# A change to a kernel

A Trainium2 kernel in raw Bass. Each change is traced through the code before it is run; then its result is given, and at the end why.

## The inputs

From the reference program:

~~~python
kernel_name = 'mk_flamingo_gated_d2_seqx_r8_9a86ac'
~~~

The reference program's inputs, by name, type and shape:

~~~text
x: float32 [4, 256, 256]
ctx_512: float32 [4, 256, 64]
g_xattn: float32 [2]
g_ffn: float32 [2]
L0_xattn_W0: float32 [8, 64, 32]
L0_xattn_a_self0: float32 [8, 32]
L0_xattn_a_neigh0: float32 [8, 32]
L0_xattn_b0: float32 [8, 32]
L0_xattn_W1: float32 [8, 256, 32]
L0_xattn_a_self1: float32 [8, 32]
L0_xattn_a_neigh1: float32 [8, 32]
L0_xattn_b1: float32 [8, 32]
L0_ffn_gate_w: float32 [704, 256]
L0_ffn_up_w: float32 [704, 256]
L0_ffn_down_w: float32 [256, 704]
L0_ffn_gate_s: float32 [704]
L0_ffn_up_s: float32 [704]
L0_ffn_down_s: float32 [256]
L1_xattn_Wq: float32 [64, 64]
L1_xattn_Wk: float32 [64, 64]
L1_xattn_gamma_raw: float32 []
L1_ffn_gate_w: float32 [8, 256]
L1_ffn_w1: float32 [8, 512, 256]
L1_ffn_w2: float32 [8, 256, 512]
L1_ffn_w3: float32 [8, 512, 256]
~~~

## The kernel

This version passes the check below. Parts that the changes do not touch are left out, as marked.

~~~python
from contextlib import ExitStack
import concourse.bass as bass
from concourse import mybir
F32, I32, U32, BF16 = mybir.dt.float32, mybir.dt.int32, mybir.dt.uint32, mybir.dt.bfloat16
ALU = mybir.AluOpType
ACT = mybir.ActivationFunctionType
AX = mybir.AxisListType
P = 128
B, N, C = 4, 256, 256
T = B * N // P
D = 64
H, FO = 8, 32
# ... lines 13 to 28 left out
HT = T // 2
# ... lines 30 to 40 left out
def build(nc, x_in, ctxT_in, g_xattn, g_ffn, gamma, w0_in, w0T_in, b0_in, w1_in, w1T_in, a_in, b1_in,
# ... lines 42 to 44 left out
    f_dram = [nc.dram_tensor(f"graph_rows{b}", [N, C], F32, kind="Internal").ap() for b in range(B)]
    ctx = ExitStack()
    with ctx:
# ... lines 48 to 51 left out
        PS = ctx.enter_context(nc.psum_tensor("PS", [P, 8, 512], F32))
# ... lines 53 to 55 left out
        before = sb("before", [P, P])
# ... lines 57 to 90 left out
        hot = e1[:, 2 * 1024:3 * 1024].bitcast(BF16).rearrange("p (t c) -> p t c", t=T)
        hotT = e1[:, 3 * 1024:4 * 1024].bitcast(BF16).rearrange("p (b m c) -> p b m c", b=B, m=2)
        feat = e2[:, 2 * 1024:4 * 1024].rearrange("p (t c) -> p t c", t=T)
        picked = e3[:, 2 * 1024:4 * 1024].rearrange("p (t c) -> p t c", t=T)
# ... lines 95 to 97 left out
        gix = sb("gix", [P, T], U32)
# ... lines 99 to 110 left out
        mix = wbuf[0:D, 0, 256:256 + D]
# ... lines 112 to 120 left out
        guess = sb("guess", [P, T])
# ... lines 122 to 134 left out
        lead = sb("lead", [P, T])
# ... lines 136 to 141 left out
        flag = sb("flag", [P, 3], I32)
# ... lines 143 to 210 left out
        dve_done = sem("dve_done")
        act_done = sem("act_done")
        pool_done = sem("pool_done")
        pool_passed = sem("pool_passed")
# ... lines 215 to 219 left out
        sim_copied = sem("sim_copied")
# ... lines 221 to 237 left out
        hotT_done = sem("hotT_done")
# ... lines 239 to 242 left out
        index_ready = sem("index_ready")
        h0_done = sem("h0_done")
        h0_exp = sem("h0_exp")
        h0_ready = sem("h0_ready")
        feat_done = sem("feat_done")
        feat_exp = sem("feat_exp")
        token_ready = sem("token_ready")
        feat_stored = [sem(f"feat_stored{b}") for b in range(B)]
        row_picked = [sem(f"row_picked{t}") for t in range(T)]
        x_squared = sem("x_squared")
        norms_ready = sem("norms_ready")
        lead_ready = sem("lead_ready")
        graph_over = sem("graph_over")
        bad_counted = sem("bad_counted")
        flag_ready = sem("flag_ready")
        general = sem("general")
        xn_ready = sem("xn_ready")
        xnT_done = sem("xnT_done")
        xnT_copied = sem("xnT_copied")
        ffn_g_done = sem("ffn_g_done")
        ffn_u_done = sem("ffn_u_done")
        ffn_silu = sem("ffn_silu")
        ffn_h_ready = sem("ffn_h_ready")
        down_done = sem("down_done")
        down_read = sem("down_read")
        rows_stored = sem("rows_stored")
        out_stored = sem("out_stored")
        scores_done = sem("scores_done")
        scores_read = sem("scores_read")
        d_ready = sem("d_ready")
        ek_ready = sem("ek_ready")
        onehots_ready = sem("onehots_ready")
        count_done = sem("count_done")
        rank_done = sem("rank_done")
        rh_ready = sem("rh_ready")
        ph_ready = sem("ph_ready")
        eoff_ready = sem("eoff_ready")
        blocks_ready = sem("blocks_ready")
        list_done = sem("list_done")
        list_ready = sem("list_ready")
        coef_ready = sem("coef_ready")
        gidx_set = sem("gidx_set")
        gathered = [sem(f"gathered{q}") for q in range(2)]
        xgT_done = sem("xgT_done")
        xgT_copied = sem("xgT_copied")
        up1_done = sem("up1_done")
        up3_done = sem("up3_done")
        silu_ready = sem("silu_ready")
        gated = sem("gated")
        hhT_done = sem("hhT_done")
        hhT_copied = sem("hhT_copied")
        y_done = sem("y_done")
        y_scaled = sem("y_scaled")
        sidx_set = sem("sidx_set")
        scattered = [sem(f"scattered{q}") for q in range(2)]
        CONSTS = 20
        HIDDEN_BANK = FEAT_BANK = (6, 4)
        SIM_BANK = (2, 3, 6, 7)
        FLAG_BANK, FLAG_AT = 1, 64
        FFN_TURN_BANK = 6
        WARM_UP = 14
# ... lines 304 to 311 stand in the diff
                    ("kept", 0), ("ffn_up", 1, 2), ("ffn_up", 1, 3), ("ffn_up", 1, 4),
                    ("ffn_up", 1, 5), ("turn_moe", 0), ("router", 0), ("ffn_down", 1), ("lost", 1), ("ffn_down", 2),
# ... lines 314 to 332 stand in the diff
                     ("ffn_up", 1, 2), ("attn_out", 0), ("moe_stats", 0), ("ffn_up", 1, 3), ("norm_moe", 0), ("ffn_up", 1, 4),
                     ("ffn_up", 1, 5), ("choices", 0), ("keep", 1),
# ... lines 335 to 341 stand in the diff
        LN = order(DVE_ORDER, ("norm_var", "attn_stats", "moe_stats"))
        XT = order(PE_ORDER, ("turn_ffn", "turn_moe"))
        HEAD_STEPS = 12
        PRE_STEPS, MID_STEPS, POST_STEPS = 8, 7, 6
        BATCH_STEPS = PRE_STEPS + MID_STEPS + POST_STEPS + 2 * H * HEAD_STEPS
        def pairs_in_use(engine):
            engine.wait_ge(blocks_ready, 1)
            return engine.value_load(blocks[0:1, 1:2], min_val=0, max_val=OVER // 2)
        block = ctx.enter_context(nc.Block())
        @block.sync
        def _(sp):
            xv = x_in.rearrange("(t p) c -> p t c", p=P)
            sp.dma_start(ctxT[:, :], ctxT_in).then_inc(ctx_loaded, 16)
            sp.dma_start(w0x[:, 0:H * FO], w0_in).then_inc(ctx_loaded, 16)
            sp.dma_start(x[:, 0:HT, :], xv[:, 0:HT, :]).then_inc(x_loaded[0], 16)
            sp.dma_start(w1x[:, :, 0:H * FO], w1_in.rearrange("(k p) n -> p k n", p=P)).then_inc(w1_loaded, 16)
            sp.dma_start(b1[:, :], rows(b1_in)).then_inc(w1_loaded, 16)
            sp.dma_start(x[:, HT:T, :], xv[:, HT:T, :]).then_inc(x_loaded[1], 16)
            sp.wait_ge(x_loaded[1], 16)
            for w, src in ((gw, gw_in), (uw, uw_in)):
                sp.dma_start(w[:, :, :], src.rearrange("(k p) n -> p k n", p=P)).then_inc(ffn_loaded, 16)
            for v, src in ((gs, gs_in), (us, us_in)):
                sp.dma_start(v[:, :], src).then_inc(ffn_loaded, 16)
            def load_expert(e):
                for w, src in ((e1, e1_in), (e3, e3_in), (e2, e2_in)):
                    sp.dma_start(w[:, e * 1024:(e + 1) * 1024], src[e]).then_inc(experts_loaded, 16)
            def load_down():
                sp.dma_start(dw[:, 0:FULL, :], dw_in[0:FULL * P, :].rearrange("(k p) n -> p k n", p=P))\
                  .then_inc(ffn_loaded, 16)
                sp.dma_start(dw[P - TAIL:P, FULL, :], dw_in[FULL * P:INTER, :]).then_inc(ffn_loaded, 16)
                sp.dma_start(dsr[:, :], rows(ds_in)).then_inc(ffn_loaded, 16)
            for b in range(B):
                if b == 2:
                    load_down()
                sp.wait_ge(token_ready, b + 1)
                sp.dma_start(f_dram[b].rearrange("(t p) c -> p t c", p=P),
                             feat[:, 2 * b:2 * b + 2, :]).then_inc(feat_stored[b], 16)
            sp.dma_start(rg[:, :, :], rg_in.rearrange("(k p) n -> p k n", p=P)).then_inc(router_loaded, 16)
            sp.wait_ge(graph_over, HT)
            for e in range(2):
                load_expert(e)
            sp.wait_ge(graph_over, T)
            for e in (2, 3, 4, 7):
                load_expert(e)
            for p, (t, n) in enumerate(PARTS):
                if p == 1:
                    sp.wait_ge(down_done, len(PARTS))
                    load_expert(5)
                    load_expert(6)
                sp.wait_ge(x3_ready, p + 1)
                sp.dma_start(out.rearrange("(t p) c -> p t c", p=P)[:, t:t + n, :],
# ... lines 393 to 397 left out
            sp.wait_ge(rows_stored, 16 * len(PARTS))
        @block.gpsimd
        def _(pool):
            done = [0]
            def own(ins):
                done[0] += 1
                ins.then_inc(pool_done, 1)
                pool.wait_ge(pool_done, done[0])
            pool.memset(ones[:, :], 1.0).then_inc(ones_ready, 1)
            pool.memset(nhalf[:, :], -0.5).then_inc(consts, 1)
            pool.memset(one8[:, :], 1.0).then_inc(consts, 1)
            own(pool.memset(ident[:, :], 0.0))
            pool.affine_select(out=ident[:, :], in_=ident[:, :], compare_op=ALU.not_equal, fill=1.0,
                               base=0, pattern=[[-1, P]], channel_multiplier=1).then_inc(consts, 1)
            own(pool.memset(before[:, :], 1.0))
            pool.affine_select(out=before[:, :], in_=before[:, :], compare_op=ALU.is_gt, fill=0.0,
                               base=0, pattern=[[1, P]], channel_multiplier=-1).then_inc(consts, 1)
            own(pool.memset(first_row[:, :], 0.0))
            pool.memset(first_row[0:1, :], 1.0).then_inc(consts, 1)
            small = dict(allow_small_or_imprecise_dtypes=True)
            pool.iota(iota_p[:, :], [[1, P]], base=0, channel_multiplier=0, **small).then_inc(consts, 1)
            pool.iota(iota_e[:, :], [[1, E]], base=0, channel_multiplier=0, **small).then_inc(consts, 1)
            pool.iota(iota_q[:, :], [[P, E]], base=0, channel_multiplier=0, **small).then_inc(consts, 1)
            pool.iota(iota_w[:, :], [[-2 * P, E]], base=(FIRST - 2) * P, channel_multiplier=0, **small)\
                .then_inc(consts, 1)
            pool.iota(iota_b[:, :], [[1, NL]], base=0, channel_multiplier=0, **small).then_inc(consts, 1)
            own(pool.memset(same_e[:, :, :], 1.0))
            pool.memset(same_e[:, :, 0], 0.0).then_inc(consts, 1)
            pool.iota(token[:, 0, :], [[0, 2], [1, T]], base=1, channel_multiplier=0, **small).then_inc(consts, 1)
            pool.iota(token[:, 1, :], [[0, 2 * T]], base=0, channel_multiplier=1, **small).then_inc(consts, 1)
            pool.memset(zc[:, 0:2 * C], 0.0).then_inc(consts, 1)
            pool.memset(dw[0:P - TAIL, FULL, :], 0.0).then_inc(consts, 1)
            pool.memset(hT[0:P - TAIL, FULL, :], 0.0).then_inc(consts, 1)
            pool.wait_ge(consts, 3)
            pool.tensor_copy(ident16[:, :], ident[:, :]).then_inc(consts, 1)
            pool.memset(half_power[:, :], 0.5).then_inc(consts, 1)
            pool.memset(norms[:, :], 0.0).then_inc(consts, 1)
            own(pool.iota(node[:, :], [[P, 2]], base=0, channel_multiplier=1, **small))
            pool.tensor_copy(node16[:, :], node[:, :]).then_inc(consts, 1)
            pool.wait_ge(consts, CONSTS)
            bound = pool.to_reg(B * N - 1)
            last_node = pool.to_reg(N - 1)
            def deviations(name, i):
                n = LN[name, i]
                first, tiles = (PARTS[i][0] % HT, PARTS[i][1]) if name in ("attn_stats", "moe_stats") else (0, HT)
                pool.wait_ge(var_ready, n + 1)
                pool.tensor_tensor(rstd[:, first:first + tiles], veps[:, first:first + tiles],
                                   nhalf[:, 0:tiles], ALU.pow).then_inc(rstd_ready, 1)
            def spread(h):
                cols = slice(h * HT, (h + 1) * HT)
# ... lines 448 to 463 stand in the diff
                elif name == "spread":
                    spread(*at)
                elif name == "gather_rows":
                    gather_rows(*at)
            def gather(j, ids):
                q = j % 2
                pool.sem_inc(pool_passed)
                pool.indirect_dma_start(
                    out=xg[q], out_offset=None, in_=xn3_dram, in_offset=bass.IndirectOffsetOnAxis(ap=ids, axis=0),
                    bounds_check=bound, oob_is_err=False).then_inc(gathered[q], 16)
            def scatter(j, ids):
                q = j % 2
                pool.wait_ge(y_scaled, j + 1)
                pool.sem_inc(pool_passed)
                pool.indirect_dma_start(
                    out=out, out_offset=bass.IndirectOffsetOnAxis(ap=ids, axis=0), in_=yv[q], in_offset=None,
                    bounds_check=bound, oob_is_err=False, compute_op=ALU.add).then_inc(scattered[q], 16)
            def column(j):
                return idsu[:, j:j + 1]
            def gather_over(o, q):
                pool.tensor_copy(gidx[q][:, :], idsu[:, bass.ds(o + FIRST, 1)]).then_inc(gidx_set, 1)
                pool.wait_ge(gidx_set, o + 1)
                pool.sem_inc(pool_passed)
                pool.indirect_dma_start(
                    out=xg[q], out_offset=None, in_=xn3_dram,
                    in_offset=bass.IndirectOffsetOnAxis(ap=gidx[q][:, 0:1], axis=0),
                    bounds_check=bound, oob_is_err=False).then_inc(gathered[q], 16)
            def scatter_over(o, q):
                pool.tensor_copy(sidx[q][:, :], idsu[:, bass.ds(o + FIRST, 1)]).then_inc(sidx_set, 1)
                pool.wait_ge(sidx_set, o + 1)
                pool.wait_ge(y_scaled, o + (FIRST + 1))
                pool.sem_inc(pool_passed)
                pool.indirect_dma_start(
                    out=out, out_offset=bass.IndirectOffsetOnAxis(ap=sidx[q][:, 0:1], axis=0),
                    in_=yv[q], in_offset=None,
                    bounds_check=bound, oob_is_err=False, compute_op=ALU.add).then_inc(scattered[q], 16)
            pool.wait_ge(list_ready, 1)
            pool.wait_ge(rows_stored, 16 * len(PARTS))
            pool.wait_ge(out_stored, 16 * len(PARTS))
            gather(0, column(0))
            gather(1, column(1))
            for j in range(FIRST + 1):
                pool.wait_ge(xgT_done, j + 1)
                pool.wait_ge(gathered[j % 2], 16 * (j // 2 + 1))
                if j + 2 < FIRST:
                    gather(j + 2, column(j + 2))
                else:
                    gather_over(j + 2 - FIRST, j % 2)
                if j >= 2:
                    pool.wait_ge(scattered[j % 2], 16 * (j // 2))
# ... lines 514 to 532 left out
        def _(act):
# ... lines 534 to 545 left out
            def mix_in(h):
                act.wait_ge(qk_done, 1)
                act.activation(mix, PS[0:D, 2, 0:D], copy).then_inc(qk_copied, 1)
            def queries(h):
# ... lines 550 to 552 left out
            def sims(h):
                for q in range(4):
                    act.wait_ge(sim_done, q + 1)
                    act.activation(sim[:, 2 * q:2 * q + 2, :],
                                   PS[:, SIM_BANK[q], :].rearrange("p (a n) -> p a n", a=2),
                                   copy, scale=1.0 / 16.0).then_inc(sim_copied, 1)
            def weights(h):
# ... lines 560 to 579 left out
            def count(n, h):
# ... lines 581 to 595 left out
            def choice(h):
# ... lines 597 to 627 left out
            def graph_check(h):
                act.wait_ge(flag_ready, 1)
                r = act.value_load(flag[0:1, 0:1], min_val=0, max_val=1)
                with act.If(r):
                    general_path()
            def turn_ffn(h):
                act.wait_ge(xnT_done, XT["turn_ffn", h] + 1)
# ... lines 635 to 642 left out
            def ffn_up(h, it):
# ... lines 644 to 653 left out
            steps = dict(mix=mix_in, queries=queries, sims=sims, count=count, weights=weights, sigmoids=sigmoids,
                         sum_x=sum_x, sum_ctx=sum_ctx, sum_hidden=sum_hidden, hot=graph_hot, choice=choice,
                         hidden=hidden, feat=graph_feat,
                         gates=gates_in, graph_check=graph_check, turn_ffn=turn_ffn, ffn_up=ffn_up, turn_moe=turn_moe)
# ... lines 658 to 695 left out
            with act.Fori(0, pairs) as i:
                for q in range(2):
# ... lines 698 to 705 left out
                    scale_y(j - 1, other, coef[:, bass.ds(j - 1, 1)])
# ... lines 707 to 709 left out
            scale_y(last, 0, coef[:, bass.ds(last, 1)])
        @block.vector
        def _(dve):
# ... lines 713 to 737 left out
            FILL = {("move", 2, 0): 1, ("ffn_up", 0, 2): 2, ("ffn_up", 0, 3): 3, ("ffn_up", 0, 4): 2, ("move", 2, 1): 1,
                    ("ffn_up", 0, 5): 12}
            def half(t, h):
                return t[:, h * HT:(h + 1) * HT, :]
            def spread(h):
                dve.wait_ge(sim_copied, 2 * h + 2)
# ... lines 744 to 749 left out
            def guess_rows(h):
                cols = slice(h * HT, (h + 1) * HT)
                dve.wait_ge(row_dev_ready, h + 1)
                own(dve.scalar_tensor_tensor(out=guess[:, cols], in0=row_dev[:, cols], scalar=-GUESS,
                                             in1=row_mv[:, cols, 0], op0=ALU.mult, op1=ALU.subtract))
                dve.tensor_copy(bar[:, 0, cols], guess[:, cols]).then_inc(guess_ready[h], 1)
            def move(n, h):
# ... lines 757 to 761 left out
                own(dve.tensor_tensor(guess[:, cols], guess[:, cols], step[:, cols], ALU.subtract))
                ins = dve.tensor_copy(bar[:, n, cols], guess[:, cols])
# ... lines 764 to 767 left out
            def below(h):
                cols = slice(h * HT, (h + 1) * HT)
                own(dve.tensor_scalar(guess[:, cols], guess[:, cols], -1.0, None, ALU.mult))
                for t in range(h * HT, (h + 1) * HT, 2):
                    pair = ((0, t), (1, t + 1))
                    for q, i in pair:
                        n = mark(dve.tensor_scalar(work[:, q, :], sim[:, i, :], guess[:, i:i + 1], 0.0, ALU.is_ge,
# ... lines 775 to 816 left out
            def search_in_full(h):
# ... lines 818 to 820 left out
                with dve.Fori(0, HT) as t:
                    tile = sim[:, h * HT:(h + 1) * HT, :].rearrange("p t n -> p (t n)")[:, bass.ds(t * N, N)]
# ... lines 823 to 836 left out
                    dve.tensor_copy(bar[:, 3, h * HT:(h + 1) * HT][:, bass.ds(t, 1)], top8[:, k:k + 1]).then_inc(s, 1)
                dve.wait_ge(s, HT * one)
            def keep(h):
                search(STEPS, h)
                dve.wait_ge(lost_counted, h + 1)
                dve.tensor_scalar(flag[:, 1 + h:2 + h], PS[:, 6, 0:1], 1.0, None, ALU.min).then_inc(lost_ready, 1)
                dve.wait_ge(lost_ready, h + 1)
                with dve.If(dve.value_load(flag[0:1, 1 + h:2 + h], min_val=0, max_val=1)):
# ... lines 845 to 849 left out
            def pick(h):
# ... lines 851 to 854 left out
                for t in range(h * HT, (h + 1) * HT):
                    dve.tensor_scalar(hot[:, t, :], x[:, t, :], top[:, t, 0:1], None, ALU.is_ge)\
                       .then_inc(hot_ready, 1)
            def lead_check(h):
                own(dve.tensor_tensor(lead[:, :], top[:, :, 0], top[:, :, 1], ALU.subtract))
                dve.wait_ge(x_squared, 2)
                dve.tensor_scalar(far[:, :], squares[:, :], APART / C, APART * EPS, ALU.mult, ALU.add)
                own(dve.tensor_tensor(lead[:, :], lead[:, :], lead[:, :], ALU.mult))
                own(dve.tensor_tensor(apart[:, :].rearrange("p (a t) -> p a t", a=2),
                                      lead[:, :].rearrange("p (a t) -> p a t", a=2),
# ... lines 865 to 868 left out
            def graph_flag(h):
                dve.wait_ge(bad_counted, 1)
                own(dve.tensor_copy(sums[:, 0:6], PS[:, FLAG_BANK, FLAG_AT:FLAG_AT + 6]))
# ... lines 872 to 877 left out
                dve.tensor_scalar(flag[:, 0:1], sums[:, 6:7], 1.0, None, ALU.min).then_inc(flag_ready, 1)
            def scale_down(h):
# ... lines 880 to 884 left out
            def scales(h):
# ... lines 886 to 899 left out
            def feat_elu(h, p):
# ... lines 901 to 904 left out
                dve.tensor_tensor(feat[:, t:t + 2, :].rearrange("p t c -> p (t c)"), PS[:, FEAT_BANK[h] + p, :], zp,
                                  ALU.max).then_inc(token_ready, 1)
            def index(h):
                cols = slice(h * HT, (h + 1) * HT)
                dve.wait_ge(composed, h + 1)
                dve.tensor_scalar(gix[:, cols], PS[:, 0, 8:8 + HT], float(N - 1), None, ALU.min).then_inc(index_ready, 1)
            def add_graph(h):
                if h == 0:
                    dve.wait_ge(gates_tanh, 1)
                for i in range(HT + 1):
                    t = h * HT + i
                    if i < HT:
                        dve.wait_ge(row_picked[t], 16)
                        dve.scalar_tensor_tensor(out=x[:, t, :], in0=picked[:, t, :], scalar=tg[:, 0:1], in1=x[:, t, :],
# ... lines 919 to 923 left out
            def general_path():
                g = general
                dve.memset(gnm[:, :], 0.0).then_inc(g, 1)
                def heads(start, at, b):
                    with dve.Fori(0, H) as hd:
                        k = start + hd * HEAD_STEPS + at
                        dve.wait_ge(g, k)
                        for m in range(2):
                            ins = dve.tensor_scalar(gD[:, m, :], ident[:, :],
                                                    gfeat[:, m, bass.ds(hd + (H * FO + H), 1)], None, ALU.mult)
                        ins.then_inc(g, 1)
                        dve.wait_ge(g, k + 2)
                        for m in range(2):
                            ins = dve.tensor_scalar(gEa[:, m, :], PS[:, 6, 0:N],
                                                    gfeat[:, m, bass.ds(hd + H * FO, 1)], None, ALU.add)
# ... lines 939 to 954 left out
                        for m in range(2):
                            ins = dve.tensor_scalar(gout[:, m, bass.ds(hd * FO, FO)],
# ... lines 957 to 959 left out
                with dve.Fori(0, B) as b:
                    start = b * BATCH_STEPS + 1
                    dve.wait_ge(g, start)
                    dve.tensor_copy(gctxT[:, :], ctxT[:, bass.ds(b * N, N)])
                    for m in range(2):
                        ins = dve.bn_stats(gstat[:, m, :], flat[:, bass.ds(b * (2 * C) + m * C, C)])
# ... lines 966 to 977 left out
                    for m in range(2):
                        ins = dve.tensor_scalar(mask[:, m, :], flat[:, bass.ds(b * (2 * C) + m * C, C)], gmv[:, m, 0:1],
# ... lines 980 to 1012 left out
                    xb = flat[:, bass.ds(b * (2 * C), 2 * C)]
# ... lines 1014 to 1018 left out
            def graph_check(h):
                dve.wait_ge(flag_ready, 1)
                r = dve.value_load(flag[0:1, 0:1], min_val=0, max_val=1)
# ... lines 1022 to 1028 left out
            def norm_var(h):
                spreads()
            def norm_ffn(h):
                if h == 1:
                    dve.wait_ge(xnT_done, 1)
                deviations(LN["norm_var", h])
                normalise(h * HT, HT).then_inc(xn_ready, 1)
            def ffn_up(h, it):
# ... lines 1037 to 1081 left out
            def norm_moe(p):
                t, n = PARTS[p]
                if p == 0:
                    dve.wait_ge(xnT_done, XT["turn_ffn", 1] + 1)
# ... lines 1086 to 1102 left out
            steps = dict(pick=pick, lead=lead_check, flag=graph_flag, add_graph=add_graph, spread=spread, guess=guess_rows,
                         move=move, keep=keep, attn_out=attn_out, scales=scales, index=index, scale_down=scale_down,
                         hidden_elu=hidden_elu, feat_elu=feat_elu, graph_check=graph_check, norm_var=norm_var,
                         norm_ffn=norm_ffn, ffn_up=ffn_up, ffn_down=ffn_down, attn_stats=attn_stats, attn=attn, moe_stats=moe_stats, norm_moe=norm_moe,
# ... lines 1107 to 1190 left out
            own(dve.tensor_tensor(Fk[:, 1], second[:, :, :], Fk[:, 1], ALU.mult))
            dve.wait_ge(ek_ready, 1)
            own(dve.tensor_tensor(flat4(Ek), flat4(Ek), flat4(Fk), ALU.mult))
            own(dve.tensor_reduce(mk[:, :], Ek[:, :, :, :].rearrange("p k t e -> p (k t) e"), AX.X, ALU.add))
            own(dve.reciprocal(mk[:, :], mk[:, :]))
            own(dve.tensor_scalar(mk[:, :], mk[:, :], tg[:, 3:4], None, ALU.mult))
            own(dve.tensor_copy(parts[:, 0, :], mk[:, :]))
            own(dve.tensor_tensor(rest[:, :], mk[:, :], parts[:, 0, :], ALU.subtract))
            own(dve.tensor_copy(parts[:, 1, :], rest[:, :]))
            own(dve.tensor_tensor(parts[:, 2, :], rest[:, :], parts[:, 1, :], ALU.subtract))
            for n in range(3):
                ins = dve.tensor_tensor(RH[:, 3 + n], RH[:, 0], parts[:, n, :].unsqueeze(2).to_broadcast([P, 2 * T, NL]),
                                        ALU.mult)
            ins.then_inc(rh_ready, 1)
            dve.wait_ge(list_done, 2)
            own(dve.tensor_copy(coef[:, :], PS[:, 7, 0:NL]))
            for n in range(1, 3):
                ins = dve.tensor_tensor(coef[:, :], coef[:, :], PS[:, 7, n * NL:(n + 1) * NL], ALU.add)
                if n == 1:
                    own(ins)
            ins.then_inc(coef_ready, 1)
            def gate(j, me):
                dve.wait_ge(silu_ready, j + 1)
                dve.wait_ge(up3_done, j + 1)
                dve.tensor_tensor(hh[me], th[:, me, :], PS[:, 2 + me, :], ALU.mult).then_inc(gated, 1)
            for j in range(FIRST + 1):
                if j >= 2:
                    dve.wait_ge(y_done, j - 1)
                gate(j, j % 2)
            with dve.Fori(0, pairs_in_use(dve)) as i:
                for q in range(2):
                    j = i * 2 + (FIRST + 1 + q)
                    dve.wait_ge(y_done, j - 1)
                    gate(j, (q + 1) % 2)
        @block.tensor
        def _(pe):
            def open_clock_gate(n, bank):
                for _ in range(n):
                    pe.matmul(PS[:, bank, 0:P], ones[:, :], ones[:, :], start=True, stop=True)
            def stay_warm(n):
                open_clock_gate(n, 3)
            def mix_weights(h):
                pe.wait_ge(qk_loaded, 32)
                pe.matmul(PS[0:D, 2, 0:D], wq[:, :], wk[:, :], start=True, stop=True).then_inc(qk_done, 1)
            def queries(h):
                pe.wait_ge(qk_copied, 1)
                for q in range(2):
                    pe.matmul(PS[0:D, 2 + q, :], mix, ctxT[:, q * 512:(q + 1) * 512],
                              start=True, stop=True).then_inc(qk_done, 1)
            def sims(h):
                pe.wait_ge(qk_copied, 3)
                for t in range(T):
                    b = t // 2
                    if t == HT:
                        pe.wait_ge(token_ready, 2)
                    mm = pe.matmul(PS[:, SIM_BANK[b], (t % 2) * N:(t % 2 + 1) * N],
                                   th[0:D, t // HT, (t % HT) * P:(t % HT + 1) * P],
                                   ctxT[:, b * N:(b + 1) * N], start=True, stop=True)
                    if t % 2:
                        mm.then_inc(sim_done, 1)
            def weights(h):
                pe.wait_ge(logits_loaded, 48)
                pe.wait_ge(hotT_copied, 2)
                for k in range(2):
                    pe.matmul(PS[0:D, 1, 0:2 * H], w0T[:, k, :], avec[:, 0, k, :], start=(k == 0), stop=(k == 1))
                for f in range(2):
                    for k in range(2):
                        mm = pe.matmul(PS[:, 1, (f + 1) * 2 * H:(f + 2) * 2 * H], w1T[:, k, f * P:(f + 1) * P],
                                       avec[:, 1, k, :], start=(k == 0), stop=(k == 1))
                mm.then_inc(wa_done, 1)
            def hidden(h):
                if h == 0:
                    pe.wait_ge(ctx_loaded, 16 * 2)
                for k in range(2):
                    pe.matmul(PS[:, HIDDEN_BANK[h] + k, :], w0x[:, k * P:(k + 1) * P], ctxT[:, h * HN:(h + 1) * HN],
                              start=True, stop=True).then_inc(h0_done, 1)
            def graph_feat(h, p):
                pe.wait_ge(h0_ready, 2 * h + 2)
                if h == 0 and p == 0:
                    pe.wait_ge(w1_loaded, 16 * 2)
                for i in range(2):
                    t = h * HT + 2 * p + i
                    to = PS[:, FEAT_BANK[h] + p, i * C:(i + 1) * C]
                    pe.matmul(to, first_row[:, :], b1[:, :], start=True, stop=False)
                    for k in range(2):
                        mm = pe.matmul(to, h0T[:, k, t * P:(t + 1) * P], w1x[:, k, 0:C], start=False, stop=(k == 1))
                mm.then_inc(feat_done, 1)
            def graph_hot(h):
                if h == 1:
                    pe.wait_ge(index_ready, 1)
                    pe.wait_ge(wa_copied, 1)
                for b in range(2):
                    pe.wait_ge(hot_ready, HT * h + 2 * b + 2)
                    for m in range(2):
                        for n in range(2):
                            mm = pe.matmul(PS[:, b, m * 256 + n * P:m * 256 + (n + 1) * P],
                                           hot[:, h * HT + 2 * b + n, m * P:(m + 1) * P], ident16[:, :],
                                           start=True, stop=True)
                    mm.then_inc(hotT_done, 1)
            def choice(h):
                pe.wait_ge(hotT_copied, 2 * h + 2)
                for i in range(HT):
                    for m in range(2):
                        mm = pe.matmul(PS[:, 0, i:i + 1], hotT[:, 2 * h + i // 2, m, (i % 2) * P:(i % 2 + 1) * P],
                                       node16[:, m:m + 1], start=(m == 0), stop=(m == 1))
                mm.then_inc(choice_done, 1)
            def compose(h):
                pe.wait_ge(choice_copied, h + 1)
                for i in range(HT):
                    for m in range(2):
                        t = h * HT + 2 * (i // 2) + m
                        mm = pe.matmul(PS[:, 0, 8 + i:9 + i], hotT[:, 2 * h + i // 2, m, (i % 2) * P:(i % 2 + 1) * P],
                                       chosen[:, t:t + 1], start=(m == 0), stop=(m == 1))
                mm.then_inc(composed, 1)
            def general_path():
                g = general
                def heads(start, at):
                    with pe.Fori(0, H) as hd:
                        k = start + hd * HEAD_STEPS + at
                        pe.wait_ge(g, k + 1)
                        for m in range(2):
                            mm = pe.matmul(PS[:, 6, m * P:(m + 1) * P], ones[:, :], gD[:, m, :], start=True, stop=True)
                        mm.then_inc(g, 1)
                        pe.wait_ge(g, k + 8)
                        for m in range(2):
                            for n in range(2):
                                mm = pe.transpose(PS[:, 7, m * 256 + n * P:m * 256 + (n + 1) * P],
                                                  gEa[:, n, m * P:(m + 1) * P], ident[:, :])
                        mm.then_inc(g, 1)
                        pe.wait_ge(g, k + 10)
                        for n in range(2):
                            for m in range(2):
                                mm = pe.matmul(PS[:, 6, n * FO:(n + 1) * FO], gEb[:, m, n * P:(n + 1) * P],
                                               gfeat[:, m, bass.ds(hd * FO, FO)], start=(m == 0), stop=(m == 1))
                        mm.then_inc(g, 1)
                with pe.Fori(0, B) as b:
                    start = b * BATCH_STEPS + 1
                    pe.wait_ge(g, start + 3)
                    for m in range(2):
                        mm = pe.matmul(PS[:, 6 + m, 0:WX], gctxT[:, m * P:(m + 1) * P], w0x[:, :],
                                       start=True, stop=True)
                    mm.then_inc(g, 1)
                    heads(start, PRE_STEPS)
                    k = start + (PRE_STEPS + H * HEAD_STEPS)
                    pe.wait_ge(g, k)
                    for m in range(2):
                        for n in range(2):
                            mm = pe.transpose(PS[:, 6, m * 256 + n * P:m * 256 + (n + 1) * P],
                                              gout[:, n, m * P:(m + 1) * P], ident[:, :])
                    mm.then_inc(g, 1)
                    pe.wait_ge(g, k + 5)
                    for m in range(2):
                        for kk in range(2):
                            mm = pe.matmul(PS[:, 6 + m, 0:WX], gout[:, kk, m * P:(m + 1) * P], w1x[:, kk, :],
                                           start=(kk == 0), stop=(kk == 1))
                    mm.then_inc(g, 1)
                    heads(start, PRE_STEPS + H * HEAD_STEPS + MID_STEPS)
                pe.wait_ge(g, 1 + B * BATCH_STEPS)
            def graph_flag(h):
                pe.wait_ge(norms_ready, 2)
                pe.wait_ge(wa_copied, 1)
                pe.wait_ge(lead_ready, 1)
                pe.matmul(PS[:, FLAG_BANK, FLAG_AT:FLAG_AT + 6], ones[:, :], norms[:, :], start=True, stop=True)\
                  .then_inc(bad_counted, 1)
            def graph_check(h):
                pe.wait_ge(flag_ready, 1)
                r = pe.value_load(flag[0:1, 0:1], min_val=0, max_val=1)
                with pe.If(r):
                    general_path()
            def turn_tokens(n, bank, at, tiles):
                pe.wait_ge(xn_ready, n + 1)
                for i in range(tiles):
                    for k in range(2):
                        mm = pe.transpose(PS[:, bank + k, i * P:(i + 1) * P], xn[:, at + i, k * P:(k + 1) * P],
                                          ident[:, :])
                mm.then_inc(xnT_done, 1)
            def turn_ffn(h):
                turn_tokens(XT["turn_ffn", h], FFN_TURN_BANK, 0, HT)
                if h == 0:
                    pe.wait_ge(ffn_loaded, 16 * 7)
                    pe.wait_ge(index_ready, 2)
            def ffn_up(h, it):
                n = h * IT + it
                if n >= 2:
                    pe.wait_ge(ffn_h_ready, n - 1)
                if it == 0:
                    pe.wait_ge(xnT_copied, XT["turn_ffn", h] + 1)
                for w, bank, ready in ((gw, n % 2, ffn_g_done), (uw, 2 + n % 2, ffn_u_done))[0:2 if it < FULL else 1]:
                    for k in range(2):
                        mm = pe.matmul(PS[:, bank, :], w[:, k, it * P:(it + 1) * P], xnT[:, h, k, :],
                                       start=(k == 0), stop=(k == 1))
                    mm.then_inc(ready, 1)
            def ffn_down(p):
                t, n = PARTS[p]
                pe.wait_ge(ffn_h_ready, IT * (t // HT + 1))
                if p == 0:
                    pe.wait_ge(token_ready, 4)
                    pe.wait_ge(dw_scaled, 1)
                if p == 1:
                    pe.wait_ge(down_read, 1)
                for i in range(t % HT, t % HT + n):
                    for it in range(IT):
                        mm = pe.matmul(PS[:, 4 + i // 2, (i % 2) * 256:(i % 2 + 1) * 256],
                                       hT[:, it, i * P:(i + 1) * P], dw[:, it, :],
                                       start=(it == 0), stop=(it == IT - 1))
                mm.then_inc(down_done, 1)
            def lost(h):
                pe.wait_ge(xnT_copied, XT["turn_ffn", 1] + 1)
                if h == 1:
                    pe.wait_ge(scores_read, 1)
                pe.wait_ge(found_ready, h + 1)
                pe.matmul(PS[:, 6, 0:1], ones[:, :], found[:, 1, 2 * h + 1:2 * h + 2], start=True, stop=True)\
                  .then_inc(lost_counted, 1)
            def kept(h):
                pe.wait_ge(xnT_copied, XT["turn_ffn", 1] + 1)
                if h == 1:
                    pe.wait_ge(scores_read, 1)
                pe.wait_ge(a2_ready, HT * (h + 1))
                for b in range(2):
                    for m in range(2):
                        for n in range(2):
                            mm = pe.transpose(PS[:, 6 + b, m * 256 + n * P:m * 256 + (n + 1) * P],
                                              a2[:, h * HT + 2 * b + n, m * P:(m + 1) * P], ident[:, :])
                mm.then_inc(a2T_done, 1)
            def turn_moe(p):
                t, n = PARTS[p]
                turn_tokens(XT["turn_moe", p], TURN_BANK[p], t % HT, n)
            def router(p):
                t, n = PARTS[p]
                pe.wait_ge(xnT_copied, XT["turn_moe", p] + 1)
                pe.wait_ge(router_loaded, 16)
                for i in range(n):
                    at = (t % HT + i) * P
                    for k in range(2):
                        mm = pe.matmul(PS[:, TURN_BANK[p], i * E:(i + 1) * E], xnT[:, t // HT, k, at:at + P],
                                       rg[:, k, :], start=(k == 0), stop=(k == 1))
                mm.then_inc(scores_done, 1)
            steps = dict(mix=mix_weights, queries=queries, sims=sims, weights=weights, hidden=hidden, feat=graph_feat,
                         hot=graph_hot, choice=choice, compose=compose, stay_warm=stay_warm,
                         flag=graph_flag, graph_check=graph_check, turn_ffn=turn_ffn, ffn_up=ffn_up, ffn_down=ffn_down, lost=lost, kept=kept,
                         turn_moe=turn_moe, router=router)
            pe.wait_ge(ones_ready, 1)
            open_clock_gate(WARM_UP, 7)
            pe.wait_ge(consts, CONSTS)
            for name, *at in PE_ORDER:
                if name in steps:
                    steps[name](*at)
            pe.wait_ge(onehots_ready, 1)
            pe.wait_ge(down_read, len(PARTS))
            Os_flat = Os[:, :, :].rearrange("p e t -> p (e t)")
            pe.matmul(PS[:, 4, 0:E * T], ones[:, :], Os_flat, start=True, stop=True).then_inc(count_done, 1)
# ... lines 1442 to 1474 left out
            def up_over(w, bank, q, at, ready):
                for k in range(2):
                    mm = pe.matmul(PS[:, bank + q, :], xgT[q][:, k, :], w[:, bass.ds(at + k * F, F)],
# ... lines 1478 to 1484 left out
            def down_over(o, q, at):
                pe.wait_ge(hhT_copied, o + 1)
                pe.wait_ge(y_scaled, o + (FIRST - 1))
                for k in range(4):
                    mm = pe.matmul(PS[:, 6 + q, 0:C], hhT[q][:, k * P:(k + 1) * P],
                                   e2[:, bass.ds(at + k * C, C)], start=(k == 0), stop=(k == 3))
                mm.then_inc(y_done, 1)
            def expert(o):
                return pe.value_load(eoff[0:1, bass.ds(o, 1)], min_val=0, max_val=(E - 1) * 1024)
# ... lines 1494 to 1585 left out
~~~

## The check

Each version is built for the chip and then run in the instruction-level simulator with its race detector on. The run must end, and the outputs must be finite and agree with the reference within bounds. A version can fail by a data race, a semaphore race, a deadlock, NaN or inf, wrong values, a read of memory that it has not written, or a refusal by the build. The simulator fills memory that was never written with NaN and refuses most reads of bytes that still belong to an earlier tile. The race detector takes semaphore waits and drains, with what follows from them, as order. Queue order serves between TensorE's matmuls and transposes, except in the row-tile case below; on another engine it does not order a compute instruction's write after an earlier compute instruction's read, whatever the distance. It also counts as data races, when nothing orders them, two engines on one PSUM bank and 32-partition quadrant, reads included; two matmuls from different row tiles of one tiling mode into one bank and quadrant; and two Pool instructions in which different Q7 cores both read or both write the same 16 partitions, the cores being counted from each operand's start partition. A wait on an engine's compute instruction covers its earlier compute instructions. Most reads of SBUF or PSUM bytes last written under another tensor's name are refused, padding included.

## Change 1, to the kernel above

~~~diff
--- before.py
+++ after.py
@@ -304,8 +304,8 @@
         PARTS = ((0, HT), (HT, HT // 2), (HT + HT // 2, HT // 2))
         TURN_BANK = (6, 0, 2)
         PE_ORDER = [("hidden", 0), ("hidden", 1), ("stay_warm", 5), ("feat", 0, 0), ("hot", 0), ("feat", 0, 1), ("choice", 0),
-                    ("mix", 0), ("stay_warm", 3), ("compose", 0), ("feat", 1, 0), ("weights", 0), ("queries", 0), ("flag", 0),
-                    ("feat", 1, 1), ("graph_check", 0), ("hot", 1), ("sims", 0), ("choice", 1), ("compose", 1),
+                    ("mix", 0), ("stay_warm", 3), ("compose", 0), ("feat", 1, 0), ("weights", 0), ("feat", 1, 1), ("flag", 0),
+                    ("hot", 1), ("queries", 0), ("choice", 1), ("compose", 1), ("graph_check", 0), ("sims", 0),
                     ("turn_ffn", 0),
                     ("ffn_up", 0, 0), ("ffn_up", 0, 1), ("ffn_up", 0, 2), ("ffn_up", 0, 3), ("ffn_up", 0, 4),
                     ("ffn_up", 0, 5), ("turn_ffn", 1), ("ffn_up", 1, 0), ("ffn_down", 0), ("lost", 0), ("ffn_up", 1, 1),
@@ -314,19 +314,18 @@
                     ("kept", 1), ("turn_moe", 1), ("turn_moe", 2), ("router", 1), ("router", 2)]
         ACT_ORDER = [("hidden", 0), ("sum_x", 0), ("hidden", 1), ("sum_ctx", 0), ("sum_hidden", 0), ("feat", 0, 0), ("hot", 0),
                      ("gates", 0), ("sum_x", 1), ("feat", 0, 1), ("choice", 0), ("mix", 0), ("sum_hidden", 1), ("feat", 1, 0),
-                     ("weights", 0), ("queries", 0),
-                     ("feat", 1, 1), ("graph_check", 0), ("hot", 1), ("sims", 0),
-                     ("choice", 1), ("turn_ffn", 0), ("ffn_up", 0, 0), ("count", 0, 0), ("ffn_up", 0, 1), ("count", 1, 0), ("ffn_up", 0, 2),
+                     ("weights", 0), ("feat", 1, 1), ("hot", 1), ("queries", 0), ("choice", 1), ("graph_check", 0), ("sims", 0),
+                     ("turn_ffn", 0), ("ffn_up", 0, 0), ("count", 0, 0), ("ffn_up", 0, 1), ("count", 1, 0), ("ffn_up", 0, 2),
                      ("count", 0, 1), ("ffn_up", 0, 3), ("count", 1, 1), ("ffn_up", 0, 4), ("sigmoids", 0),
                      ("ffn_up", 0, 5), ("turn_ffn", 1), ("sigmoids", 1), ("ffn_up", 1, 0), ("ffn_up", 1, 1),
                      ("ffn_up", 1, 2), ("ffn_up", 1, 3), ("ffn_up", 1, 4), ("ffn_up", 1, 5), ("turn_moe", 0),
                      ("turn_moe", 1), ("turn_moe", 2)]
         DVE_ORDER = [("hidden_elu", 0), ("pick", 0), ("feat_elu", 0, 0), ("hidden_elu", 1), ("feat_elu", 0, 1), ("index", 0),
-                     ("pick", 1), ("lead", 0), ("feat_elu", 1, 0), ("scales", 0), ("flag", 0), ("graph_check", 0),
-                     ("add_graph", 0), ("norm_var", 0), ("feat_elu", 1, 1),
-                     ("norm_ffn", 0), ("index", 1),
-                     ("spread", 0), ("guess", 0), ("spread", 1), ("ffn_up", 0, 0), ("guess", 1), ("move", 1, 0), ("scale_down", 0),
-                     ("ffn_up", 0, 1), ("add_graph", 1), ("norm_var", 1), ("move", 2, 0), ("norm_ffn", 1),
+                     ("pick", 1), ("feat_elu", 1, 0), ("lead", 0), ("scales", 0), ("flag", 0), ("feat_elu", 1, 1), ("graph_check", 0),
+                     ("index", 1), ("add_graph", 0), ("norm_var", 0), ("spread", 0),
+                     ("norm_ffn", 0), ("guess", 0), ("add_graph", 1), ("norm_var", 1),
+                     ("spread", 1), ("guess", 1), ("norm_ffn", 1), ("move", 1, 0), ("ffn_up", 0, 0), ("scale_down", 0),
+                     ("ffn_up", 0, 1), ("move", 2, 0),
                      ("ffn_up", 0, 2), ("move", 1, 1), ("ffn_up", 0, 3),
                      ("ffn_up", 0, 4), ("move", 2, 1), ("ffn_up", 0, 5), ("ffn_up", 1, 0), ("keep", 0),
                      ("ffn_up", 1, 1), ("ffn_down", 0), ("attn_stats", 0), ("attn", 0, 0),
@@ -335,7 +334,8 @@
                      ("ffn_down", 1), ("attn_stats", 1), ("ffn_down", 2), ("attn_stats", 2), ("attn", 1, 1),
                      ("attn_out", 1), ("attn_out", 2), ("moe_stats", 1),
                      ("moe_stats", 2), ("norm_moe", 1), ("norm_moe", 2), ("choices", 1), ("choices", 2)]
-        POOL_ORDER = [("gather_rows", 0), ("norm_var", 0), ("spread", 0), ("spread", 1), ("gather_rows", 1), ("norm_var", 1),
+        POOL_ORDER = [("gather_rows", 0), ("gather_rows", 1), ("gather_rows", 2), ("norm_var", 0), ("spread", 0),
+                      ("gather_rows", 3), ("norm_var", 1), ("spread", 1),
                       ("attn_stats", 0), ("moe_stats", 0), ("attn_stats", 1), ("attn_stats", 2), ("moe_stats", 1),
                       ("moe_stats", 2)]
         order = lambda steps, names: {step: n for n, step in enumerate(s for s in steps if s[0] in names)}
@@ -448,16 +448,15 @@
                 pool.wait_ge(row_var_ready, h + 1)
                 pool.tensor_tensor(row_dev[:, cols], row_mv[:, cols, 1], half_power[:, cols], ALU.pow)\
                     .then_inc(row_dev_ready, 1)
-            def gather_rows(h):
-                pool.wait_ge(index_ready, h + 1)
-                for b in range(2 * h, 2 * h + 2):
-                    pool.wait_ge(feat_stored[b], 16)
-                    for t in range(2 * b, 2 * b + 2):
-                        pool.sem_inc(pool_passed)
-                        pool.indirect_dma_start(
-                            out=picked[:, t, :], out_offset=None, in_=f_dram[b],
-                            in_offset=bass.IndirectOffsetOnAxis(ap=gix[:, t:t + 1], axis=0),
-                            bounds_check=last_node, oob_is_err=False).then_inc(row_picked[t], 16)
+            def gather_rows(b):
+                pool.wait_ge(index_ready, b // 2 + 1)
+                pool.wait_ge(feat_stored[b], 16)
+                for t in range(2 * b, 2 * b + 2):
+                    pool.sem_inc(pool_passed)
+                    pool.indirect_dma_start(
+                        out=picked[:, t, :], out_offset=None, in_=f_dram[b],
+                        in_offset=bass.IndirectOffsetOnAxis(ap=gix[:, t:t + 1], axis=0),
+                        bounds_check=last_node, oob_is_err=False).then_inc(row_picked[t], 16)
             for name, *at in POOL_ORDER:
                 if (name, *at) in LN:
                     deviations(name, *at)
~~~

### Trace

1. The hunks, in the diff's order.
   - PE_ORDER: `("feat", 1, 1)` moves before `("flag", 0)`. `("hot", 1)` moves to directly after the flag matmul, then queries, choice 1, compose 1, and only then `("graph_check", 0)` and sims. This touches banks 0, 1, 2, 3, 5, 6, 7.
   - ACT_ORDER: feat (1,1), hot 1, queries, choice 1, graph_check, sims. This touches `hotT`, `sim`, and the copy semaphores.
   - DVE_ORDER: `feat_elu` (1,0) moves before lead and `feat_elu` (1,1) before graph_check. `index` 1 moves before `add_graph` 0. The spreads, guesses, norm_ffn 1 and move (1,0) are rearranged.
   - POOL_ORDER: gather_rows becomes four steps, interleaved with norm_var and spread.
   - `gather_rows(b)`: one batch per call. This touches `gix`, `picked`, `feat_stored[b]`, `row_picked[t]`.

2. Constants: T = 4·256/128 = 8, HT = 4. Hidden uses banks 6,7 (h=0) and 4,5 (h=1). Feat (0,p) uses 6+p and feat (1,p) uses 4+p. Hot uses banks 0 and 1, choice and compose bank 0, weights bank 1 columns 0:48, and flag bank 1 columns 64:70.

3. PE hunk, feat (1,1) earlier. It waits `h0_ready` 2·1+2 = 4, given by hidden_elu 1, which precedes feat_elu (1,0) on DVE. Bank 5 last held hidden (1), k=1, which that elu consumed; the elu's body is left out, but the wait is the same one feat (1,0) uses for bank 4. Nothing new here.

4. PE hunk, flag followed by hot 1. The flag step waits `norms_ready` 2, `wa_copied` 1 and `lead_ready` 1, then writes `PS[:, FLAG_BANK, FLAG_AT:FLAG_AT + 6]`, bank 1 columns 64..69, and increments `bad_counted`. The reader is DVE: `dve.wait_ge(bad_counted, 1)`, then `own(dve.tensor_copy(sums[:, 0:6], PS[:, FLAG_BANK, FLAG_AT:FLAG_AT + 6]))`. DVE signals the end of that work with `flag_ready`.

5. What follows on PE now? `graph_hot(1)` waits `index_ready` 1 and `wa_copied` 1.
   - b=0 waits `hot_ready` 4·1+0+2 = 6 and writes bank 0.
   - b=1 waits `hot_ready` 4+2+2 = 8 and writes `PS[:, 1, m*256 + n*P : ...]`. With m=0, n=0 that is bank 1 columns 0..127, which contain 64..69.

   Is any of these waits met only after the DVE read?
   - `hot_ready` 8 comes from pick 1, four increments per pick, and pick 1 stands before lead and flag in DVE_ORDER.
   - `index_ready` 1 comes from index 0, earlier still.
   - `wa_copied` is a copy of the weights result, and PE already passed it before the flag matmul.

   None follows the read of `sums`.

6. Did the former order have a closing wait? It ran flag, feat (1,1), graph_check, hot 1. PE's graph_check opens with `pe.wait_ge(flag_ready, 1)`, and the `flag_ready` instruction depends on the copy through `own`. That wait now stands after compose 1, so it no longer precedes the bank 1 write.

7. Could another PE instruction between flag and hot 1 close it? There is none in the new PE_ORDER. DVE starts its read only once `bad_counted` reaches 1, and PE runs on into four bank 0 matmuls and then the bank 1 matmuls without waiting. The write and the read are unordered in both directions. The Trainium skill's page on PSUM says two engines on the same bank and quadrant at once are a collision, and it calls for semaphore guards by bank and quadrant. Here even the columns overlap, so the flag count could also be replaced by transposed one-hot data.

8. ACT is affected too. Its hot 1 copy waits `hotT_done`, which hot 1's matmuls raise. That copy reads bank 1 with no printed link to DVE's flag read either. Its body is left out, so this remains secondary.

9. Deadlock check up to that point. PE's flag needs lead, which follows feat_elu (1,0). That elu needs feat (1,0) on PE and ACT, both before weights. DVE scales precedes DVE flag; `norms_ready`'s producer is left out, but scales and lead both run before DVE blocks on `bad_counted`. ACT's feat (1,1) needs PE feat (1,1), which is before flag. No cycle shows, so the machine reaches the bad pair.

10. Later PE steps. Queries write banks 2,3 after `qk_copied` 1. Sims' banks 6,7 are guarded by `token_ready` 2 at t=4. compose 1 waits `choice_copied` 2 and precedes PE's graph_check. DVE's index 1 waits `composed` 2, reached without help from DVE after flag. turn_ffn 0 needs `index_ready` 2, given by index 1. These hold together.

11. Pool hunk. Batches 0 and 1 wait `index_ready` 1, batches 2 and 3 wait 2 (2//2+1 and 3//2+1). Tiles are 0,1 / 2,3 / 4,5 / 6,7, one `row_picked[t]` each. gather 2 before norm_var 0 needs index 1 and `feat_stored[2]` (token 3), and DVE has issued both before add_graph 0. guess 0 needs Pool's spread 0, which precedes gather 3. gather 3 precedes norm_var 1 and spread 1, matching DVE's add_graph 1, norm_var 1, spread 1. Order closes by those positions.

12. DVE's `norm_ffn(1)` waits `xnT_done` 1, and PE's turn_ffn 0 needs only xn from norm_ffn 0 and `index_ready` 2, both earlier. move (1,0) now precedes DVE ffn_up (0,0). PE's first two ffn_up steps (n = 0, 1) need no `ffn_h_ready`, so ACT can reach its count (0,0) unless a left-out line in ACT's ffn_up says otherwise. Its wait is not shown.

13. Weighing: the pair in step 5, TensorE's hot 1 write into bank 1 against VectorE's flag read of columns 64..69, has no ordering wait on any schedule. It is met before sims, the norms or the FFN. Wrong values could follow from it, but the race is met first. The forecast is a data race on PSUM bank 1.

Verdict before the run: it fails with a data race (chance of passing: 3 in 100).

### Result

The version failed with a data race.

~~~text
PsumBankConflict: PSUM bank conflict (core 0): DVE READ(PS) and the earlier PE WRITE(PS) both use PSUM bank 1, partitions 0-31, and nothing orders them: the earlier instruction is PE instruction #90 and engine DVE is only synchronized with PE instructions through #82.
Prior Instruction I-2168 :  PE Matmult out=[dt.float32@PS_set+896:[[4096, 128], [1, 128]]] in=[dt.bfloat16@ident16_set:[[128, 128], [1, 128]], dt.bfloat16@e1_set+6016:[[16384, 128], [1, 128]]] start_tensor_calc=True stop_tensor_calc=True tile_size=(128, 128) tile_position=(0, 0)  update:S[hotT_done]++1
Current Instruction I-993 : DVE TensorCopy wait:S[bad_counted]>=1 out=[dt.float32@sums_set:[[8, 128], [1, 6]]] in=[dt.float32@PS_set+576:[[4096, 128], [1, 6]]]  update:S[dve_done]++1
~~~

## Trying a fix

Step 7 found it: I-2168, PE #90, writes PS+896 (bank 1, column 384); I-993 reads PS+576 (column 64); DVE knows PE through #82. Hot 1's b=1 needs `flag_ready` 1. Likewise `turn_ffn` 0 lost the sims guard on banks 6 and 7: it needs `sim_copied` 4.

~~~diff
--- before.py
+++ after.py
@@ -1281,4 +1281,6 @@
                 for b in range(2):
                     pe.wait_ge(hot_ready, HT * h + 2 * b + 2)
+                    if h == 1 and b == FLAG_BANK:
+                        pe.wait_ge(flag_ready, 1)
                     for m in range(2):
                         for n in range(2):
@@ -1365,4 +1367,6 @@
                 mm.then_inc(xnT_done, 1)
             def turn_ffn(h):
+                if h == 0:
+                    pe.wait_ge(sim_copied, 4)
                 turn_tokens(XT["turn_ffn", h], FFN_TURN_BANK, 0, HT)
                 if h == 0:
~~~

`flag_ready` follows the copy out of bank 1, and nothing printed before it on DVE needs hot 1, so no cycle appears. `compose` 1 now precedes sims and DVE's `spread(0)` waits only `sim_copied` 2, so the second wait orders ACT's reads of banks 6 and 7 before the transposes; ACT issues four such increments first. The risk left is reuse of scratch in left-out bodies, since the DVE spreads now stand between `norm_var` and `norm_ffn`. Chance of passing: 72 in 100.

The patched version passed the check.

The pass confirms the repair, a cure: hot 1's bank 1 writes now follow the flag read. On PE, queries, choice 1 and compose 1 queue behind that wait too, so their overlap with DVE's flag work is given up; the bank 0 half keeps it. The `sim_copied` wait was not tested alone, and its need rests partly on left-out `choice`, `spread` and norm bodies. The patched version was not run on a chip.

## Why change 1 failed

The deciding rule is that the accesses of two engines to one PSUM bank and quadrant must be ordered, by a semaphore wait or a drain or by what follows from them, whatever the columns. It stands in the message and in the Trainium skill's PSUM page, so the fault can occur on a chip too, as a collision error with wrong data; change 1 was not run there. Before the change, the `flag_ready` wait in PE's `graph_check`, placed ahead of hot 1, protected the flag read, though it was written there for the branch value.

The trace in hindsight. The forecast was right. Steps 4 to 7 decided it. The message's matmul is the last of the four in bank 1; step 5 followed the first, of the same unguarded group.

Step 12 is false in "needs only xn from norm_ffn 0 and `index_ready` 2": in change 1, `turn_ffn` 0 raises `xnT_done` after `xn_ready` alone, then waits `ffn_loaded` 112 and `index_ready` 2. For the same reason, step 10's `index_ready` 2 does not hold back the transposes, and that step did not ask whether ACT's sims copies had left banks 6 and 7. Its "These hold together" was too wide: no printed wait of change 1 puts those copies before the transposes.

Step 8 rested on ACT's left-out hot body; in the patched version hot 1's bank 1 matmuls follow the flag read, so a copy behind their `hotT_done` does too. Steps 3 and 12 also leaned on left-out bodies. The patched version's pass bears on the later orders of steps 10 to 12 only with the added `sim_copied` wait in place.

To carry over. When steps of an engine's order list are moved, list the waits and increments inside each moved step and check whether two engines' accesses to one PSUM bank and quadrant, reads included, relied on one of them for their order, whatever the columns.
